# A change to a kernel

A Trainium2 kernel in Tile. Each change is traced through the code before it is run; then its result is given, and at the end why.

## The inputs

From the reference program:

~~~python
kernel_name = 'mk_conv_attn_hybrid_d2_conv_nchw384_2a8d00'
~~~

The reference program's inputs, by name, type and shape:

~~~text
x: float32 [8, 384, 32, 32]
L0_conv_qkv_w: float32 [384, 1152]
L0_conv_qkv_b: float32 [1152]
L0_conv_proj_w: float32 [384, 384]
L0_conv_proj_b: float32 [384]
L0_conv_mlp_w1: float32 [2, 192]
L0_conv_mlp_b1: float32 [192]
L0_conv_mlp_w2: float32 [192, 8]
L0_conv_mlp_b2: float32 [8]
L1_attn_qkv_w: float32 [1152, 384]
L1_attn_proj_w: float32 [384, 384]
L1_attn_proj_b: float32 [384]
L1_ffn_W1: float32 [1536, 384]
L1_ffn_b1: float32 [1536]
L1_ffn_W2: float32 [384, 1536]
L1_ffn_b2: float32 [384]
~~~

## The kernel

This version passes the check below. Parts that the changes do not touch are left out, as marked.

~~~python
from contextlib import ExitStack
import concourse.bass as bass
import concourse.tile as tile
from concourse import bass_isa, mybir
from concourse._compat import with_exitstack
from concourse.bass import ts
from concourse.masks import make_identity
F32 = mybir.dt.float32
F32R = mybir.dt.float32r
AF = mybir.ActivationFunctionType
ALU = mybir.AluOpType
AX = mybir.AxisListType
PSUM = bass.MemoryType.PSUM
DRAM = bass.MemoryType.DRAM
P = 128
QP = P // 2
B, C, IH, IW = 8, 384, 32, 32
N = IH * IW
KC = C // P
MT = N // P
HALF = 512
NH = N // HALF
H0, D0 = 8, 48
S0 = 64
NP0 = H0 // 2
# ... lines 26 to 30 left out
GW = 2 * IH - QROWS
GROUPS = 32
H1, D1 = 6, 64
NP1 = H1 // 2
# ... lines 35 to 40 left out
LAG = 2
class _Later:
    def __init__(self):
        self.due = []
    def after(self, steps, work):
        self.due.append([steps, work])
# ... lines 47 to 56 left out
def _pipeline(units, first, second):
    held = []
    for u in units:
        held.append((u, first(u)))
        if len(held) > LAG:
            second(*held.pop(0))
    for h in held:
        second(*h)
def _layer0(tc, ins, x1, flag):
    nc = tc.nc
    x = ins["x"]
    with ExitStack() as ctx:
        const = ctx.enter_context(tc.tile_pool(name="a_const", bufs=1))
        xp = ctx.enter_context(tc.tile_pool(name="a_x", bufs=1))
        qkp = ctx.enter_context(tc.tile_pool(name="a_qk", bufs=NP0))
        ep = ctx.enter_context(tc.tile_pool(name="a_e", bufs=9))
        small = ctx.enter_context(tc.tile_pool(name="a_small", bufs=2))
        dram = ctx.enter_context(tc.tile_pool(name="a_dram", bufs=2, space=DRAM))
        ps = ctx.enter_context(tc.tile_pool(name="a_ps", bufs=4, space=PSUM))
        def mm2(name):
            return ps.tile([P, NH, HALF], F32, tag="p", name=name)
        def etile(name, shape=(P, N)):
            return ep.tile(list(shape), F32, tag="e", name=name)
        def flat2(t):
            return t.rearrange("p h q -> p (h q)")
        later = _Later()
        rsqrt = const.tile([P, 1], F32, tag="rsqrt", name="rsqrt")
        over = const.tile([P, 1], F32, tag="over", name="over")
        nc.gpsimd.memset(rsqrt, -0.5)
        nc.gpsimd.memset(over, -1.0)
# ... lines 87 to 89 left out
        def backwards(last, *dims):
            dims = [(1, n) if isinstance(n, int) else n for n in dims]
            return bass.AP(last.tensor, last.offset, [last.ap[0]] + [[-s, n] for s, n in dims])
        QT, QN = 32, 2 * HALF
        rel = etile("rel")
# ... lines 95 to 106 left out
        with nc.allow_non_contiguous_dma(reason="a bias, once"):
# ... lines 108 to 113 left out
        table = dram.tile([H0, NREL], F32, tag="table", name="table", bufs=1)
        def load(b):
            t = xp.tile([P, KC, N], F32, tag="xn", name=f"xn{b}")
# ... lines 117 to 122 left out
        bqk = const.tile([P, 2, NP0], F32, tag="bqk", name="bqk")
        bv = const.tile([P, C], F32, tag="bv", name="bv")
        wp = const.tile([P, NP0, C], F32, tag="wp", name="wp")
# ... lines 126 to 130 left out
        def load_weights_qk():
# ... lines 132 to 136 left out
            with nc.allow_non_contiguous_dma(reason="a bias, once"):
                for j in range(2):
                    nc.sync.dma_start(
                        bqk[j * S0 : j * S0 + D0],
                        bass.AP(
                            qkv_b.tensor, qkv_b.offset + j * D0, [[1, D0], [C, 2], [2 * D0, NP0]]
                        ),
                    )
        def load_weights_v_out():
            nc.sync.dma_start(wv, qkv_w[:, 2 * C : 3 * C].rearrange("(k p) c -> p k c", p=P))
            nc.sync.dma_start(bv, qkv_b[2 * C : 3 * C].partition_broadcast(P))
            pw = ins["L0_conv_proj_w"]
            for j in range(2):
                nc.sync.dma_start(
                    wp[j * S0 + SP : (j + 1) * S0],
                    bass.AP(
                        pw.tensor, pw.offset + j * D0 * C, [[C, D0], [2 * D0 * C, NP0], [1, C]]
                    ),
                )
            with nc.allow_non_contiguous_dma(reason="a bias, once"):
                nc.sync.dma_start(bp, ins["L0_conv_proj_b"].rearrange("(k p) -> p k", p=P))
        oT = const.tile([P, NP0, N], F32, tag="oT", name="oT")
        sums = const.tile([P, B, NP0, 2 * N // P], F32, tag="sums", name="sums")
        grow = const.tile([P, H0, GW, IW], F32, tag="grow", name="grow")
        WR = GW // 4
        def hidden(r):
            hids = {}
            for k in range(2):
                for a in range(2):
# ... lines 166 to 172 left out
                    hid = etile(f"hid{r}{k}{a}", (HC, 2, HALF))
# ... lines 174 to 179 left out
        def table_part(r, hids):
# ... lines 181 to 187 left out
            part = etile(f"part{r}", (P, HALF))
# ... lines 189 to 196 left out
        def grow_part(h, c):
            run = (WR - 1) * RW + IW
            wide = etile(f"wide{h}_{c}", (P, WR, RW))
# ... lines 200 to 211 left out
        def group_norm(b, xn):
# ... lines 213 to 222 left out
            def gather():
                with nc.allow_non_contiguous_dma(reason="statistics"):
# ... lines 225 to 232 left out
            def scatter():
                nc.vector.bn_aggr(mv, gs)
                nc.gpsimd.tensor_scalar(mv[:, 1:2], mv[:, 1:2], 1e-5, 0.0, ALU.add, ALU.add)
                nc.gpsimd.tensor_tensor(mv[:, 1:2], mv[:, 1:2], rsqrt[:GROUPS], ALU.pow)
# ... lines 237 to 239 left out
                nc.gpsimd.tensor_copy(of, mv.unsqueeze(1).to_broadcast([GROUPS, C // GROUPS, 2]))
                with nc.allow_non_contiguous_dma(reason="statistics"):
# ... lines 242 to 246 left out
            def apply(engine=nc.gpsimd):
                for k in range(KC):
                    engine.tensor_scalar(
# ... lines 250 to 254 left out
        def project_qk(b, xn):
            qk = {}
            for pair in range(NP0):
                t = qkp.tile([P, 2, N], F32, tag="qk", name=f"qk{b}_{pair}")
                qk[pair] = t
                for s in range(2):
# ... lines 261 to 278 left out
                    later.step()
            return qk
        def project_v(b, xn):
            for m2 in range(MT // 2):
# ... lines 283 to 295 left out
                later.step()
        acc = {}
        def scores(b, qk, u, weigh):
# ... lines 299 to 311 left out
            for j in range(2):
                e = etile(f"e{b}_{pair}_{h}_{m2}_{j}")
# ... lines 314 to 318 left out
                nc.scalar.activation(e, e, AF.Exp)
                es.append(e)
            if finish is not None:
                finish()
            return es
        def weigh(b, u, es):
            pair, h, m2 = u
            if m2 == 0:
                acc[b, pair] = mm2(f"o{b}_{pair}_{h}")
            po = acc[b, pair]
            for i in range(2):
                for r in range(2):
                    keys = ts(r, QP)
                    for j in range(2):
                        nc.tensor.matmul(
                            po[ts(j, S0), r], v[keys, 2 * m2 + i, 2 * pair + j, :],
                            es[j][keys, ts(i, HALF)], start=(m2 == 0 and i == 0),
                            stop=(m2 == MT // 2 - 1 and i == 1),
                        )
            if m2 < MT // 2 - 1:
                return None
            o = oT[:, pair, ts(h, HALF)]
            nc.scalar.copy(o, po[:, 0])
            def finish():
                nc.vector.tensor_add(o, po[:, 1], o)
                if h == NH - 1:
                    divide(b, pair)
            return finish
        def divide(b, pair):
            o = oT[:, pair]
            sd = dram.tile([2, N], F32, tag="sd", name=f"sd{b}_{pair}")
            rd = dram.tile([2, N], F32, tag="rd", name=f"rd{b}_{pair}")
            mine = sums[:, b, pair]
            inv = small.tile([P, 2 * N // P], F32, tag="inv", name=f"inv{b}_{pair}")
            for j in range(2):
                nc.sync.dma_start(sd[j : j + 1], oT[j * S0 : j * S0 + 1, pair])
            with nc.allow_non_contiguous_dma(reason="sums"):
                nc.sync.dma_start(mine, sd.rearrange("j (p c) -> (j p) c", c=2 * N // P))
# ... lines 357 to 363 stand in the diff
            later.after(3, spread)
        def project_out(b, apart=False):
            res, pps = [], [None] * KC
            for m in range(KC):
                res.append(etile(f"res{b}_{m}"))
                nc.sync.dma_start(res[m], x[b, ts(m, P)].rearrange("p h w -> p (h w)"))
            def products(m, pairs):
                if pps[m] is None:
                    pps[m] = mm2(f"pp{b}_{m}")
                for k in pairs:
                    for h in range(NH):
                        nc.tensor.matmul(
                            pps[m][:, h], wp[:, k, ts(m, P)], oT[:, k, ts(h, HALF)],
                            start=(k == 0), stop=(k == NP0 - 1),
                        )
            if apart:
                for m in range(KC):
                    products(m, range(NP0 - 1))
                later.finish()
            for m in range(KC):
                products(m, range(NP0 - 1, NP0) if apart else range(NP0))
                nc.vector.scalar_tensor_tensor(
                    res[m], flat2(pps[m]), bp[:, m : m + 1], res[m], ALU.add, ALU.add
                )
                nc.sync.dma_start(x1[b][ts(m, P), :], res[m])
        units = [
            (pair, h, m2) for pair in range(NP0) for h in range(NH) for m2 in range(MT // 2)
        ]
        with tc.manual_schedule():
            stages = group_norm(0, first)
            for stage in stages[:3]:
                stage()
            hids = [hidden(r) for r in range(2)]
            load_weights_qk()
            stages[3]()
            for r in range(2):
                table_part(r, hids[r])
            stages[4](nc.vector)
            load_weights_v_out()
            parts = [(h, c) for h in range(H0) for c in range(4)]
            def grow_parts(n):
                for _ in range(n):
                    grow_part(*parts.pop(0))
            for i in range(12):
                later.after(i + 1, lambda i=i: grow_parts(3 if i < 8 else 2))
            qk = project_qk(0, first)
            project_v(0, first)
            for b in range(B):
                held = []
                for i, u in enumerate(units):
                    done = held.pop(0) if len(held) == LAG else None
                    held.append(
                        (u, scores(b, qk, u, lambda: weigh(b, *done) if done else None))
                    )
                    if i == 1 and b + 1 < B:
                        xn = load(b + 1)
                        for at, stage in zip((5, 6, 7, 10, 13), group_norm(b + 1, xn)):
                            later.after(at, stage)
                    if i == 3 and b > 0:
                        project_out(b - 1)
                    later.step()
                if b + 1 < B:
                    qk = project_qk(b + 1, xn)
                for done in held:
                    finish = weigh(b, *done)
                    if finish is not None:
                        finish()
                if b + 1 < B:
# ... lines 432 to 438 stand in the diff
        nc.vector.tensor_scalar(good, good, -1.0, 1.0, ALU.mult, ALU.add)
        bad = const.tile([P, 1], F32, tag="bad", name="bad")
        worst = const.tile([P, 1], F32, tag="worst", name="worst")
        nc.vector.tensor_reduce(bad, good, AX.X, ALU.max)
        nc.gpsimd.partition_all_reduce(worst, bad, P, bass_isa.ReduceOp.max)
        nc.vector.tensor_copy(flag, worst)
def _layer0_shifted(tc, ins, x1):
    nc = tc.nc
    x = ins["x"]
    with ExitStack() as ctx:
        const = ctx.enter_context(tc.tile_pool(name="g_const", bufs=1))
        ident = const.tile([P, P], F32, tag="ident", name="ident")
        make_identity(nc, ident)
        gn_eps = const.tile([P, 1], F32, tag="gn_eps", name="gn_eps")
        nc.vector.memset(gn_eps, 1e-5)
        gmat = const.tile([P, KC, C], F32, tag="gmat", name="gmat")
        nc.sync.dma_start(gmat, ins["gmat"].rearrange("(k p) c -> p k c", p=P))
        wqk = const.tile([P, KC, 2, H0, S0], F32, tag="wqk", name="wqk")
        wv = const.tile([P, KC, C], F32, tag="wv", name="wv")
        bqk = const.tile([P, 2, NP0], F32, tag="bqk", name="bqk")
        bv = const.tile([P, C], F32, tag="bv", name="bv")
        wp = const.tile([P, NP0, C], F32, tag="wp", name="wp")
        bp = const.tile([P, KC], F32, tag="bp", name="bp")
        nc.gpsimd.memset(wqk, 0.0)
        nc.gpsimd.memset(bqk, 0.0)
        nc.gpsimd.memset(wp, 0.0)
        qkv_w, qkv_b = ins["L0_conv_qkv_w"], ins["L0_conv_qkv_b"]
        for k in range(KC):
            for s in range(2):
                nc.sync.dma_start(
                    wqk[:, k, s, :, 0:D0],
                    qkv_w[ts(k, P), ts(s, C)].rearrange("p (h d) -> p h d", d=D0),
                )
        nc.sync.dma_start(wv, qkv_w[:, 2 * C : 3 * C].rearrange("(k p) c -> p k c", p=P))
        nc.sync.dma_start(bv, qkv_b[2 * C : 3 * C].partition_broadcast(P))
        for h in range(H0):
# ... lines 475 to 479 left out
        with nc.allow_non_contiguous_dma(reason="a bias, once"):
# ... lines 481 to 483 left out
        xp = ctx.enter_context(tc.tile_pool(name="g_x", bufs=1))
        one = ctx.enter_context(tc.tile_pool(name="g_one", bufs=1))
        two = ctx.enter_context(tc.tile_pool(name="g_two", bufs=2))
        sp = ctx.enter_context(tc.tile_pool(name="g_s", bufs=4))
        small = ctx.enter_context(tc.tile_pool(name="g_small", bufs=4))
        ps_s = ctx.enter_context(tc.tile_pool(name="g_ps_s", bufs=2, space=PSUM))
        ps_t = ctx.enter_context(tc.tile_pool(name="g_ps_t", bufs=2, space=PSUM))
        ps_m = ctx.enter_context(tc.tile_pool(name="g_ps_m", bufs=2, space=PSUM))
# ... lines 492 to 495 left out
        def load(b):
            t = xp.tile([P, KC, N], F32, tag="x", name="x")
            nc.sync.dma_start(t, x[bass.ds(b, 1)].rearrange("o (k p) h w -> p (o k) (h w)", p=P))
            return t
        def group_norm(b, xt, xn):
            stats = small.tile([P, KC, NH, 6], F32, tag="gst", name=f"gst")
            mv = small.tile([P, KC, 2], F32, tag="gmv", name=f"gmv")
            for k in range(KC):
                for h in range(NH):
                    nc.vector.bn_stats(stats[:, k, h, :], xt[:, k, ts(h, HALF)])
# ... lines 506 to 528 left out
            nc.vector.reciprocal(rstd, rstd)
            for k in range(KC):
                nc.vector.tensor_scalar(
                    xn[:, k, :], xt[:, k, :], gmean[:, k : k + 1], rstd[:, k : k + 1],
# ... lines 533 to 547 left out
        def project_qk(b, pair, xn):
            qk = two.tile([P, 2, N], F32, tag="qk", name=f"qk{pair}")
# ... lines 550 to 567 left out
        def batch(b, xt):
            xn = one.tile([P, KC, N], F32, tag="xn", name=f"xn")
            group_norm(b, xt, xn)
            project_v(b, xn)
            oT = one.tile([P, NP0, N], F32, tag="oT", name=f"oT")
            qks, pts = {}, {}
            def scores(u):
# ... lines 575 to 581 left out
                s = ps_s.tile([P, N], F32, tag="s", name="s" + name)
# ... lines 583 to 587 left out
                e = sp.tile([P, N], F32, tag="e", name="e" + name)
# ... lines 589 to 597 left out
                nc.scalar.activation(e, e, AF.Exp, bias=nmx, accum_out=den)
                rden = small.tile([P, 1], F32, tag="rden", name="rden" + name)
                nc.vector.reciprocal(rden, den)
                nc.gpsimd.tensor_scalar(e, e, rden, 1.0, ALU.mult, ALU.mult)
                return e
            def weigh(u, e):
# ... lines 604 to 627 left out
                nc.scalar.copy(oT[rows, pair, ts(q2, 2 * P)], po[rows, 0 : 2 * P])
            units = [
                (pair, q2, j, i)
                for pair in range(NP0) for q2 in range(MT // 2) for j in range(2) for i in range(2)
            ]
            _pipeline(units, scores, weigh)
            for h in range(NH):
                for m in range(KC):
                    pp = mm(f"pp{h}_{m}")
                    for k in range(NP0):
                        nc.tensor.matmul(
                            pp, wp[:, k, ts(m, P)], oT[:, k, ts(h, HALF)],
                            start=(k == 0), stop=(k == NP0 - 1),
                        )
                    xs = xt[:, m, ts(h, HALF)]
                    nc.vector.scalar_tensor_tensor(xs, pp, bp[:, m : m + 1], xs, ALU.add, ALU.add)
            nc.sync.dma_start(x1[bass.ds(b, 1)].rearrange("o (k p) n -> p (o k) n", p=P), xt)
        with tc.For_i(0, B, 1) as b:
            batch(b, load(b))
def _relative_bias(tc, ins, grow):
    nc = tc.nc
    with ExitStack() as ctx:
        once = ctx.enter_context(tc.tile_pool(name="r_once", bufs=1))
        pool = ctx.enter_context(tc.tile_pool(name="r_pool", bufs=2))
        psum = ctx.enter_context(tc.tile_pool(name="r_psum", bufs=2, space=PSUM))
        dram = ctx.enter_context(tc.tile_pool(name="r_dram", bufs=1, space=DRAM))
# ... lines 654 to 660 left out
        with nc.allow_non_contiguous_dma(reason="a bias, once"):
            nc.sync.dma_start(b1, ins["L0_conv_mlp_b1"].rearrange("(k p) -> p k", p=HC))
        nc.sync.dma_start(w2, ins["L0_conv_mlp_w2"].rearrange("(k p) h -> p k h", p=HC))
        nc.sync.dma_start(b2, ins["L0_conv_mlp_b2"].unsqueeze(1))
        table = once.tile([H0, NREL], F32, tag="table", name="table")
        for at in range(0, NREL, HALF):
            n = min(HALF, NREL - at)
            hid = pool.tile([HC, 2, HALF], F32, tag="hid", name=f"hid{at}")
            for k in range(2):
                ph = psum.tile([HC, HALF], F32, tag="ph", name=f"ph{at}_{k}")
                nc.tensor.matmul(
                    ph[:, :n], w1[:, ts(k, HC)], rel[:, at : at + n], start=True, stop=True
                )
                nc.scalar.activation(hid[:, k, :n], ph[:, :n], AF.Gelu, bias=b1[:, k : k + 1])
            pb = psum.tile([H0, HALF], F32, tag="pb", name=f"pb{at}")
            for k in range(2):
                nc.tensor.matmul(
                    pb[:, :n], w2[:, k, :], hid[:, k, :n], start=(k == 0), stop=(k == 1)
                )
            nc.vector.tensor_scalar_add(table[:, at : at + n], pb[:, :n], b2)
        flat = dram.tile([H0, NREL], F32, tag="flat", name="flat")
        nc.sync.dma_start(flat, table)
        run = (GW - 1) * RW + IW
        for h in range(H0):
            wide = pool.tile([P, GW, RW], F32, tag="wide", name=f"wide{h}")
            src = flat[h : h + 1, :]
            for dy in range(QROWS):
                nc.sync.dma_start(
                    wide[ts(dy, IW)].rearrange("p w c -> p (w c)")[:, :run],
                    bass.AP(src.tensor, src.offset + dy * RW, [[1, IW], [1, run]]),
                )
            last = wide[:, GW - 1, IW - 1 : IW]
            nc.vector.tensor_copy(
                grow[:, h], bass.AP(last.tensor, last.offset, [last.ap[0], [-RW, GW], [-1, IW]])
            )
def _layer1(tc, ins, x1, out):
    nc = tc.nc
    with ExitStack() as ctx:
        const = ctx.enter_context(tc.tile_pool(name="b_const", bufs=1))
# ... lines 700 to 706 stand in the diff
        ps = ctx.enter_context(tc.tile_pool(name="b_ps", bufs=4, space=PSUM))
        def mm2(name):
            return ps.tile([P, NH, HALF], F32, tag="p", name=name)
        def wtile(name, shape=(P, N)):
            return work.tile(list(shape), F32, tag="w", name=name)
        def flat2(t):
            return t.rearrange("p h q -> p (h q)")
        def load(b):
            t = xp.tile([P, KC, N], F32, tag="x", name=f"bx{b}")
            nc.sync.dma_start(t, x1[b].rearrange("(k p) n -> p k n", p=P))
            return t
        def chunked(name, cols):
            t = const.tile([P, ins[name].shape[0] // P, cols], F32, tag=name, name=name)
            nc.sync.dma_start(t, ins[name].rearrange("(k p) c -> p k c", p=P))
            return t
        def per_partition(name):
            n = ins[name].shape[0] // P
            t = const.tile([P, n], F32, tag=name, name=name)
            with nc.allow_non_contiguous_dma(reason="a bias, once"):
                nc.scalar.dma_start(t, ins[name].rearrange("(k p) -> p k", p=P))
            return t
        wqkv = chunked("L1_attn_qkv_wT", 3 * C)
        first = load(0)
        wp = chunked("L1_attn_proj_wT", C)
        w1 = const.tile([P, KC, FF], F32R, tag="w1", name="w1")
        w2 = const.tile([P, FC, C], F32R, tag="w2", name="w2")
        bp = per_partition("L1_attn_proj_b")
# ... lines 734 to 742 stand in the diff
        nc.vector.memset(heads, 0.0)
        for j in range(2):
            nc.vector.memset(heads[ts(j, D1), ts(j, 16)], 1.0)
        v = const.tile([P, MT, C], F32, tag="v", name="v")
        def center():
            for at, n in ((0, 2 * HALF), (2 * HALF, 3 * C - 2 * HALF)):
                pm = mm2(f"cm{at}")
                for h in range(-(-n // HALF)):
                    w = min(HALF, n - h * HALF)
                    for k in range(KC):
                        cols = slice(at + h * HALF, at + h * HALF + w)
                        nc.tensor.matmul(
                            pm[:, h, :w], ones, wqkv[:, k, cols], start=(k == 0), stop=(k == KC - 1)
                        )
                mean = wtile(f"cmean{at}")
                nc.scalar.activation(mean[:, :n], flat2(pm)[:, :n], AF.Copy, scale=1.0 / C)
                for k in range(KC):
                    w = wqkv[:, k, at : at + n]
                    nc.vector.tensor_sub(w, w, mean[:, :n])
            for k in range(KC):
                w = wqkv[:, k, 0 : 2 * C].rearrange("p (h d) -> p h d", d=D1)
                hm = small.tile([P, 2 * H1], F32, tag="hm", name=f"hm{k}")
                nc.vector.tensor_reduce(hm, w, AX.X, ALU.add)
                nc.vector.tensor_scalar_mul(hm, hm, 1.0 / D1)
                nc.vector.tensor_sub(w, w, hm.unsqueeze(2).to_broadcast([P, 2 * H1, D1]))
        def square(name, xt, k):
            sq = wtile(f"tsq{name}_{k}")
            nc.scalar.activation(sq, xt[:, k], AF.Square)
            return sq
        def token_sums(name, xt, sqs):
            pst = mm2("ts" + name)
            for k in range(KC):
                for i, s in enumerate((xt[:, k], sqs[k])):
                    for h in range(NH):
                        nc.tensor.matmul(
# ... lines 778 to 780 left out
            rows = wtile("tr" + name, (P, HALF))
            nc.scalar.copy(rows, pst[:, 0])
            d = dram.tile([4, HALF], F32, tag="ts", name="td" + name)
            nc.sync.dma_start(d, rows[0:P:32])
            c = small.tile([P, 2, MT], F32, tag="tc", name="tc" + name)
            with nc.allow_non_contiguous_dma(reason="statistics"):
                nc.sync.dma_start(
                    c, bass.AP(d.tensor, d.offset, [[MT, P], [N, 2], [1, MT]])
                )
            return c
        def token_stats(name, c):
# ... lines 792 to 797 left out
            nc.gpsimd.tensor_tensor(var, var, rsqrt.to_broadcast([P, MT]), ALU.pow)
        def project_qk(b, pair, s, xt, dst, sq, step=True):
            pq = mm2(f"pq{b}_{pair}_{s}")
            for k in range(KC):
                for h in range(NH):
                    nc.tensor.matmul(
                        pq[:, h], wqkv[:, k, s * C + pair * P : s * C + (pair + 1) * P],
                        xt[:, k, ts(h, HALF)], start=(k == 0), stop=(k == KC - 1),
                    )
            def take():
                t = qkp.tile([P, N], F32, tag="qk", name=f"qk{b}_{pair}_{s}")
# ... lines 809 to 816 left out
                q = wtile(f"qsq{b}_{pair}_{s}")
# ... lines 818 to 822 left out
            later.step()
        def head_sums(b, pair, sq, d):
# ... lines 825 to 831 left out
            rows = wtile(f"hr{b}_{pair}", (P, HALF))
            nc.scalar.copy(rows, pst[:, 0])
            nc.sync.dma_start(d[pair], rows[0:P:16])
        def normalise_qk(b, pair, qk, d, kc, steps):
            c = small.tile([P, 8 * HALF // P], F32, tag="hc", name=f"hc{b}_{pair}")
            r = dram.tile([8, HALF], F32, tag="hi", name=f"hi{b}_{pair}")
            def spread(t):
                return t.rearrange("r q -> (r q)").rearrange("(p c) -> p c", p=P)
            with nc.allow_non_contiguous_dma(reason="statistics"):
                nc.sync.dma_start(c, spread(d[pair]))
                nc.gpsimd.tensor_scalar(c, c, D1**0.5 / (D1 - 1), 0.0, ALU.mult, ALU.add)
                nc.gpsimd.tensor_tensor(c, c, rsqrt.to_broadcast(list(c.shape)), ALU.pow)
                nc.sync.dma_start(spread(r), c)
# ... lines 845 to 852 left out
            def apply():
                rq = wtile(f"rq{b}_{pair}")
                for j in range(2):
                    nc.sync.dma_start(
                        rq[ts(j, D1)].rearrange("p (h q) -> p h q", h=NH),
                        bass.AP(
                            r.tensor, r.offset + j * HALF, [[0, D1], [2 * HALF, NH], [1, HALF]]
                        ),
                    )
                later.after(
                    steps[1], lambda: nc.vector.tensor_mul(qk[pair, 0], qk[pair, 0], rq)
                )
            later.after(steps[0], apply)
        def project_v(b, xt, m2, c=None):
            pv = mm2(f"pv{b}_{m2}")
            for i in range(2):
                for k in range(KC):
                    nc.tensor.matmul(
                        pv[:, i, 0:C],
                        xt[:, k].rearrange("c (p m) -> c m p", m=MT)[:, 2 * m2 + i],
                        wqkv[:, k, 2 * C : 3 * C], start=(k == 0), stop=(k == KC - 1),
                    )
            if c is None:
# ... lines 876 to 880 left out
            later.step()
# ... lines 882 to 884 left out
        def sign_weights(name, w):
# ... lines 886 to 890 left out
            def load():
                for g in range(NG):
                    raw.append(wtile(f"raw{name}{g}", (P, chunks, size)))
# ... lines 894 to 910 left out
        def scores(b, qk, kc, u, weigh):
            pair, h, m2 = u
            s = [mm2(f"s{b}_{pair}_{h}_{m2}_{j}") for j in range(2)]
            for i in range(2):
                for c in range(2):
                    for j in range(2):
                        rows = ts(j, D1)
# ... lines 918 to 924 left out
            for j in range(2):
                e = wtile(f"e{b}_{pair}_{h}_{m2}_{j}")
                for i in range(2):
                    m = 2 * m2 + i
                    nc.scalar.activation(
                        e[:, ts(i, HALF)], s[j][:, i], AF.Exp, scale=kc[:, pair, j, m : m + 1]
                    )
                es.append(e)
            if finish is not None:
                finish[0]()
            for j, e in enumerate(es):
                if m2 == 0:
                    total[j] = e
                elif m2 == 1:
                    t = wtile(f"t{b}_{pair}_{h}_{j}")
                    nc.vector.tensor_add(t, total[j], e)
                    total[j] = t
                else:
                    nc.vector.tensor_add(total[j], total[j], e)
                if m2 == MT // 2 - 1:
                    if h == 0:
                        folded[pair, j] = wtile(f"f{b}_{pair}_{j}")
                    t = total[j]
                    nc.vector.tensor_add(
                        folded[pair, j][:, ts(h, HALF)], t[:, 0:HALF], t[:, HALF:N]
                    )
            if finish is not None:
                finish[1]()
            return es
        def weigh(b, oT, u, es):
            pair, h, m2 = u
            if m2 == 0:
                acc[pair] = mm2(f"o{b}_{pair}_{h}")
            po = acc[pair]
            for i in range(2):
                for r in range(2):
                    keys = ts(r, QP)
                    for j in range(2):
                        at = pair * P + j * D1
                        nc.tensor.matmul(
                            po[ts(j, D1), r], v[keys, 2 * m2 + i, at : at + D1],
                            es[j][keys, ts(i, HALF)], start=(m2 == 0 and i == 0),
                            stop=(m2 == MT // 2 - 1 and i == 1),
                        )
            if m2 < MT // 2 - 1:
                return None
            o = oT[:, pair, ts(h, HALF)]
            return (
                lambda: nc.scalar.copy(o, po[:, 0]),
                lambda: nc.vector.tensor_add(o, po[:, 1], o),
            )
# ... lines 976 to 982 stand in the diff
                    nc.tensor.matmul(
                        pst[ts(2 * j + h, 32), 0], ones[:, 0:32], folded[pair, j][:, ts(h, HALF)],
                        start=True, stop=True,
                    )
            rows = wtile(f"sr{b}_{pair}", (P, HALF))
            nc.scalar.copy(rows, pst[:, 0])
            sd = dram.tile([4, HALF], F32, tag="sd", name=f"sd{b}_{pair}")
            rd = dram.tile([2, N], F32, tag="rd", name=f"rd{b}_{pair}")
            inv = small.tile([P, 2 * N // P], F32, tag="inv", name=f"inv{b}_{pair}")
            def spread(t):
                return t.rearrange("a q -> (a q)").rearrange("(p c) -> p c", p=P)
# ... lines 994 to 1008 stand in the diff
                for m in range(KC):
                    if len(pps) <= m:
                        pps.append(mm2(f"pp{b}_{m}"))
                    for k in pairs:
                        for h in range(NH):
                            nc.tensor.matmul(
                                pps[m][:, h], wp[:, k, ts(m, P)], oT[:, k, ts(h, HALF)],
                                start=(k == 0), stop=(k == NP1 - 1),
                            )
                    if NP1 - 1 in pairs:
                        nc.vector.scalar_tensor_tensor(
                            xt[:, m], flat2(pps[m]), bp[:, m : m + 1], xt[:, m], ALU.add, ALU.add
                        )
                        then(m)
        def store(b, xt, k):
            nc.sync.dma_start(out[b, ts(k, P)].rearrange("p h w -> p (h w)"), xt[:, k])
        def layer_norm(b, xt, c):
            high = wide.tile([P, KC, N], F32R, tag="o", name=f"un{b}")
            parts = []
            token_stats(f"f{b}", c)
            nc.gpsimd.tensor_mul(c[:, 0], c[:, 0], c[:, 1])
            r = dram.tile([2, N], F32, tag="lr", name=f"lr{b}")
            with nc.allow_non_contiguous_dma(reason="statistics"):
                nc.sync.dma_start(bass.AP(r.tensor, r.offset, [[MT, P], [N, 2], [1, MT]]), c)
            shift, scale = wtile(f"ls{b}"), wtile(f"lc{b}")
            nc.sync.dma_start(scale, r[1].partition_broadcast(P))
            nc.sync.dma_start(shift, r[0].partition_broadcast(P))
            un = [wtile(f"un{b}_{k}") for k in range(KC)]
            def scaled(k):
                nc.vector.tensor_mul(un[k], xt[:, k], scale)
            def shifted(k):
                nc.vector.tensor_sub(un[k], un[k], shift)
                nc.scalar.copy(high[:, k], un[k])
            def low(k):
                t = work.tile([P, N], F32R, tag="w", name=f"lun{b}_{k}")
                nc.vector.tensor_sub(t, un[k], high[:, k].bitcast(F32))
                parts.append((high[:, k], t))
# ... lines 1046 to 1060 left out
        def quant_scale(top):
            nc.vector.tensor_scalar_add(top, top, QEPS)
            nc.vector.reciprocal(top, top)
            nc.vector.tensor_scalar_mul(top, top, QB)
        def evict(y, py, bias, parts, m, engine):
            if engine is nc.scalar:
# ... lines 1067 to 1072 left out
        def feed_forward_1(b, un, between):
# ... lines 1074 to 1087 left out
            for m in range(FC):
# ... lines 1089 to 1091 left out
                y = wtile(f"y1_{b}_{m}")
                evict(y, py[m], b1, parts, m, nc.scalar)
                y1.append(y)
                later.step()
# ... lines 1096 to 1099 left out
            return y1, top
        class Supply:
            def __init__(self, b, ys, r):
                self.b, self.ys, self.r = b, ys, r
                self.parts = {}
            def gelu(self, k):
                if k < FC:
                    nc.scalar.activation(self.ys[k], self.ys[k], AF.Gelu, scale=self.r)
            def split(self, k):
                if k >= FC:
                    return
                y = self.ys[k]
                high = work.tile([P, N], F32R, tag="w", name=f"hy{self.b}_{k}")
                low = work.tile([P, N], F32R, tag="w", name=f"ly{self.b}_{k}")
                nc.vector.tensor_scalar_min(high, y, QTOP)
                nc.vector.scalar_tensor_tensor(
                    low, y, QTOP, high.bitcast(F32), ALU.min, ALU.subtract
                )
                self.parts[k] = high, low
        def feed_forward_2(b, supply, between, xt):
            py = [mm2(f"y2p{b}_{m}") for m in range(KC)]
            def products(k, m):
                for i in range(2):
                    for h in range(NH):
                        nc.tensor.matmul(
                            py[m][:, h], w2[:, k, ts(m, P)], supply.parts[k][i][:, ts(h, HALF)],
                            start=(k == 0 and i == 0), stop=(k == FC - 1 and i == 1),
                        )
            for k in range(FC):
                supply.split(k + 1)
                supply.gelu(k + 2)
                if k < FC - 2:
                    for m in range(KC):
                        products(k, m)
                between(k)
                later.step()
# ... lines 1136 to 1141 stand in the diff
                evict(y2[:, m], py[m], b2, parts, m, nc.vector if m == 1 else nc.scalar)
            top = largest(f"2_{b}", parts)
            def add(k):
                if k == 0:
                    quant_scale(top)
                nc.vector.tensor_scalar(y2[:, k], y2[:, k], top, QTOP, ALU.mult, ALU.min)
                nc.vector.scalar_tensor_tensor(
                    xt[:, k], y2[:, k], -QTOP, xt[:, k], ALU.max, ALU.add
                )
                store(b, xt, k)
            for k in range(KC):
# ... lines 1153 to 1159 stand in the diff
            def head(pair, *steps):
                head_sums(b, pair, sq, d)
                normalise_qk(b, pair, qk, d, kc, steps)
            for pair in range(NP1):
                for s in range(2):
                    project_qk(b, pair, s, xt, qk, sq)
                    if (pair, s) == (0, 1):
                        token_stats(f"a{b}", tk)
                    if s == 0 and pair > 0:
                        head(pair - 1, 2, 1)
            for work in rest:
                work()
# ... lines 1172 to 1179 stand in the diff
            return small.tile([P, NP1, 2, MT], F32, tag="kc", name=f"kc{b}")
        units = [
            (pair, h, m2) for pair in range(NP1) for h in range(NH) for m2 in range(MT // 2)
        ]
        with tc.manual_schedule():
            center()
            xt = first
            for name, w, at, totals, means, signs in (
                ("L1_ffn_W1T", w1, 1, (4, 4, 4, 5, 5), 6, (7, 7, 8, 8, 9)),
                ("L1_ffn_W2T", w2, 4, (7, 7, 8, 8, 9), 10, (11, 13, 15, 17, 19)),
            ):
                stages = sign_weights(name, w)
                later.after(at, stages[0])
                later.after(means, stages[2])
                for g in range(NG):
                    later.after(totals[g], lambda g=g, stages=stages: stages[1](g))
                    later.after(signs[g], lambda g=g, stages=stages: stages[3](g))
            qk, kc = attention_inputs(0, xt)
            behind = None
            for b in range(B):
                assert B // NG == 1
                ffn, more = b < NG, b + 1 < B
                oT = None
                held = []
                for i, u in enumerate(units):
                    done = held.pop(0) if len(held) == LAG else None
                    held.append(
# ... lines 1207 to 1213 stand in the diff
                            behind()
                            behind = None
                        oT = wide.tile([P, KC, N], F32, tag="o", name=f"oT{b}")
                        ahead = load(b + 1) if more else None
# ... lines 1218 to 1238 stand in the diff
                else:
                    nqk, sq, d, nkc = {}, {}, head_rows(b + 1), kc_tile(b + 1)
                    sqs = [square(f"a{b + 1}", ahead, k) for k in range(KC)]
                    def project(pair, s, step=True):
                        return project_qk(b + 1, pair, s, ahead, nqk, sq, step)
                    def normalise(pair, *steps):
                        normalise_qk(b + 1, pair, nqk, d, nkc, steps)
# ... lines 1246 to 1255 stand in the diff
                    fc = token_sums(f"f{b}", xt, fsq)
                    un, normal = layer_norm(b, xt, fc)
                    tk = token_sums(f"a{b + 1}", ahead, sqs)
                    project(0, 1)
                    project(1, 0)
                    head_sums(b + 1, 0, sq, d)
                    take = project(1, 1, step=False)
                    normal()
                    take()
                    def between_1():
                        head_sums(b + 1, 1, sq, d)
                        normalise(0, 5, 6)
                        normalise(1, 6, 6)
                    supply = Supply(b, *feed_forward_1(b, un, between_1))
                    supply.gelu(0)
                    supply.gelu(1)
                    take = project(2, 0, step=False)
                    supply.split(0)
                    take()
                    project(2, 1)
                    def between_2(k):
                        if k == 0:
                            head_sums(b + 1, 2, sq, d)
                            normalise(2, 6, 3)
                        elif k == 4:
                            token_stats(f"a{b + 1}", tk)
                        elif k > 4 and (k - 5) % 2 == 0:
                            scale_v(tk, (k - 5) // 2)
                    feed_forward_2(b, supply, between_2, xt)
                xt, qk, kc = ahead, nqk, nkc
@with_exitstack
def tile_conv_attn_hybrid(ctx: ExitStack, tc: tile.TileContext, ins, out):
    dram = ctx.enter_context(tc.tile_pool(name="x1", bufs=1, space=DRAM))
    x1 = dram.tile([B, C, N], F32, tag="x1", name="x1")
    state = ctx.enter_context(tc.tile_pool(name="state", bufs=1))
    flag = state.tile([P, 1], mybir.dt.int32, tag="flag", name="flag")
# ... lines 1292 to 1307 left out
def kernel(**inputs):
# ... lines 1309 to 1324 left out
    out = nc.dram_tensor("out_0_dram", (B, C, IH, IW), F32, kind="ExternalOutput").ap()
# ... lines 1326 to 1329 left out
~~~

## The check

Each version is built for the chip and then run in the instruction-level simulator with its race detector on. The run must end, and the outputs must be finite and agree with the reference within bounds. A version can fail by a data race, a semaphore race, a deadlock, NaN or inf, wrong values, a read of memory that it has not written, or a refusal by the build. The simulator fills memory that was never written with NaN and refuses most reads of bytes that still belong to an earlier tile. Tile gives a tile its slot at its first write; tiles of one tag take their slots in the order in which the code first writes them, while other ready work may be reordered; a deadlock over slots is found when the kernel is built.

## Change 1, to the kernel above

~~~diff
--- before.py
+++ after.py
@@ -357,7 +357,7 @@
                 nc.gpsimd.tensor_tensor(inv, mine, over.to_broadcast([P, 2 * N // P]), ALU.pow)
                 nc.sync.dma_start(rd.rearrange("j (p c) -> (j p) c", c=2 * N // P), inv)
             def spread():
-                rb = etile(f"rb{b}_{pair}")
+                rb = const.tile([P, N], F32, tag="rb", name=f"rb{b}_{pair}")
                 for j in range(2):
                     nc.sync.dma_start(rb[ts(j, S0)], rd[j].partition_broadcast(S0))
                 later.after(2, lambda: nc.gpsimd.tensor_mul(o, o, rb))
@@ -432,7 +432,7 @@
                     project_v(b + 1, xn)
             project_out(B - 1, apart=True)
         every = sums.rearrange("p b n c -> p (b n c)")
-        good = const.tile([P, B * NP0 * 2 * N // P], F32, tag="good", name="good")
+        good = etile("good", (P, B * NP0 * 2 * N // P))
         nc.vector.tensor_scalar(good, every, 1e-20, None, ALU.is_ge)
         nc.vector.tensor_scalar(every, every, 1e30, None, ALU.is_le)
         nc.vector.tensor_mul(good, good, every)
@@ -700,7 +700,7 @@
         xp = ctx.enter_context(tc.tile_pool(name="b_x", bufs=2))
         qkp = ctx.enter_context(tc.tile_pool(name="b_qk", bufs=2 * NP1))
         wide = ctx.enter_context(tc.tile_pool(name="b_wide", bufs=1))
-        work = ctx.enter_context(tc.tile_pool(name="b_work", bufs=17))
+        work = ctx.enter_context(tc.tile_pool(name="b_work", bufs=16))
         small = ctx.enter_context(tc.tile_pool(name="b_small", bufs=2))
         dram = ctx.enter_context(tc.tile_pool(name="b_dram", bufs=2, space=DRAM))
         later = _Later()
@@ -734,9 +734,9 @@
         b1 = per_partition("L1_ffn_b1")
         b2 = per_partition("L1_ffn_b2")
         rsqrt = const.tile([P, 1], F32, tag="rsqrt", name="rsqrt")
-        over = const.tile([P, 1], F32, tag="over", name="over")
         nc.gpsimd.memset(rsqrt, -0.5)
-        nc.gpsimd.memset(over, -1.0)
+        tiny = const.tile([P, 1], F32, tag="tiny", name="tiny")
+        nc.gpsimd.memset(tiny, 0.0)
         ones = const.tile([P, P], F32, tag="ones", name="ones")
         nc.vector.memset(ones, 1.0)
         heads = const.tile([P, 32], F32, tag="heads", name="heads")
@@ -976,7 +976,7 @@
         def weigh_last(b, oT, done):
             for finish in weigh(b, oT, *done) or ():
                 finish()
-        def divide(b, oT, pair, engine=None):
+        def divide(b, oT, pair, steps=(2, 2)):
             pst = mm2(f"sum{b}_{pair}")
             for h in range(NH):
                 for j in range(2):
@@ -994,15 +994,17 @@
             with nc.allow_non_contiguous_dma(reason="sums"):
                 nc.sync.dma_start(sd, rows[0:P:32])
                 nc.sync.dma_start(inv, spread(sd))
-                if engine is None:
-                    nc.gpsimd.tensor_tensor(inv, inv, over.to_broadcast([P, 2 * N // P]), ALU.pow)
-                else:
-                    engine.reciprocal(inv, inv)
-                nc.sync.dma_start(spread(rd), inv)
-            rb = wtile(f"rb{b}_{pair}")
-            for j in range(2):
-                nc.sync.dma_start(rb[ts(j, D1)], rd[j].partition_broadcast(D1))
-            return lambda engine: engine.tensor_mul(oT[:, pair], oT[:, pair], rb)
+            def invert():
+                nc.vector.reciprocal(inv, inv)
+                with nc.allow_non_contiguous_dma(reason="sums"):
+                    nc.sync.dma_start(spread(rd), inv)
+                rb = const.tile([P, N], F32, tag="rb", name=f"rb{b}_{pair}")
+                for j in range(2):
+                    nc.sync.dma_start(rb[ts(j, D1)], rd[j].partition_broadcast(D1))
+                later.after(
+                    steps[1], lambda: nc.vector.tensor_mul(oT[:, pair], oT[:, pair], rb)
+                )
+            later.after(steps[0], invert)
         def project_out(b, oT, xt, then):
             pps = []
             for pairs in (range(NP1 - 1), range(NP1 - 1, NP1)):
@@ -1136,6 +1138,7 @@
             for m in range(KC):
                 for k in (FC - 2, FC - 1):
                     products(k, m)
+            nc.scalar.activation(tiny, tiny, AF.Exp)
             y2 = wide.tile([P, KC, N], F32, tag="o", name=f"y2_{b}")
             parts = small.tile([P, KC], F32, tag="parts2", name=f"parts2_{b}")
             for m in range(KC):
@@ -1153,7 +1156,7 @@
                 later.after(k + 1, lambda k=k: add(k))
         def head_rows(b):
             return dram.tile([NP1, 8, HALF], F32, tag="hs", name=f"hd{b}")
-        def attention_inputs(b, xt, rest=(), then=None):
+        def attention_inputs(b, xt, rest=()):
             d, qk, sq = head_rows(b), {}, {}
             kc = kc_tile(b)
             tk = token_sums(f"a{b}", xt, [square(f"a{b}", xt, k) for k in range(KC)])
@@ -1172,8 +1175,6 @@
                 later.step()
             for m2 in range(MT // 2):
                 project_v(b, xt, m2, tk)
-            if then is not None:
-                then()
             head(NP1 - 1, 3, 2)
             return qk, kc
         def kc_tile(b):
@@ -1207,7 +1208,7 @@
                         (u, scores(b, qk, kc, u, lambda: weigh(b, oT, *done) if done else None))
                     )
                     if done and done[0][1:] == (NH - 1, MT // 2 - 1):
-                        divide(b, oT, done[0][0])(nc.gpsimd)
+                        divide(b, oT, done[0][0])
                     later.step()
                     if i == 3:
                         if behind is not None:
@@ -1218,21 +1219,16 @@
                 if not more:
                     for done in held:
                         weigh_last(b, oT, done)
-                    multiply = divide(b, oT, NP1 - 1, nc.vector)
+                    divide(b, oT, NP1 - 1)
                     later.finish()
-                    multiply(nc.vector)
                     project_out(b, oT, xt, lambda m: store(b, xt, m))
                     break
                 if not ffn:
-                    late = []
-                    def last(i, b=b, oT=oT, held=held, late=late):
+                    def last(i, b=b, oT=oT, held=held):
                         weigh_last(b, oT, held[i])
                         if i == 1:
-                            late.append(divide(b, oT, NP1 - 1))
-                    nqk, nkc = attention_inputs(
-                        b + 1, ahead, [lambda: last(0), lambda: last(1)],
-                        lambda: late[0](nc.gpsimd),
-                    )
+                            divide(b, oT, NP1 - 1)
+                    nqk, nkc = attention_inputs(b + 1, ahead, [lambda: last(0), lambda: last(1)])
                     behind = lambda b=b, oT=oT, xt=xt: project_out(
                         b, oT, xt, lambda m: store(b, xt, m)
                     )
@@ -1246,10 +1242,9 @@
                     for i in range(2):
                         project_v(b + 1, ahead, i)
                         weigh_last(b, oT, held[i])
-                    multiply = divide(b, oT, NP1 - 1, nc.vector)
+                    divide(b, oT, NP1 - 1, (1, 1))
                     for m2 in range(2, MT // 2):
                         project_v(b + 1, ahead, m2)
-                    multiply(nc.vector)
                     fsq = []
                     project_out(b, oT, xt, lambda m: fsq.append(square(f"f{b}", xt, m)))
                     project(0, 0)
~~~

### Trace

1. Hunks in order.
   - Layer 0 `spread`: `rb` leaves tag "e" (9 slots) for `const`, tag "rb", one slot of 4 KiB.
   - Layer 0 `good`: leaves `const` for tag "e".
   - `b_work`: 17 slots become 16.
   - Layer 1 constants: `over` goes, and `tiny` [P, 1] comes with a memset of 0.0.
   - Layer 1 `divide`: `steps` replaces `engine`. The reciprocal on Vector, the DMA to `rd`, the `rb` loads and the multiply are deferred, and `rb` moves to a one-slot `const` tag.
   - `feed_forward_2`: adds `nc.scalar.activation(tiny, tiny, AF.Exp)` after the products.
   - `attention_inputs`: `then` is removed.
   - Four callers of `divide` lose the returned multiply; one passes steps (1, 1).

2. Layer 0 `rb` with one slot: can a second `rb` be loaded before the first is multiplied? There are 4*2*4 = 32 units, and with LAG = 2 the unit weighed at trip i is i-2. `divide` for pair p is reached at i = 8p+9: 9, 17, 25. `later.after(3, spread)` plus `later.after(2, ...)` puts the multiply about 5 steps on, before the next divide 8 trips later. For pair 3, `divide` follows `project_qk`; the four steps of `project_v` and trip 0 of the next batch carry it to its multiply, before `project_out(b - 1)` at i = 3. In the last batch, `later.finish()` precedes the products of the last pair. The slot turns over in time, and Tile orders each new load after the old multiply.

3. `good`: its width is 8*4*2*1024//128 = 512 floats, 2 KiB, which fits a 4 KiB "e" slot. It is written by `tensor_scalar(good, every, ...)` before the multiply and the reduce read it. The work of the manual schedule precedes it, so no held score tile awaits a later reader. This closes.

4. Space: layer 0 `const` gains 4096 bytes and loses 2048, a net +2048. Layer 1 `b_work` loses 4096 and `const` gains 4096, while `tiny` takes the place of `over`. The full total cannot be formed, and growth is small.

5. Layer 1 `over`: is a reader left? The printed reader was the `pow` in `divide`, now removed. `rsqrt` still has its memset. The `reciprocal(inv, inv)` runs on Vector over an SBUF tile loaded by the DMA from `sd`; Tile tracks both accesses. No printed reader is orphaned.

6. Layer 1 `rb` and the deferred multiply. In the unit loop there are 3*2*4 = 24 units; pairs 0 and 1 divide at i = 9 and 17, and each multiply follows about 4 steps later.
   - FFN path: `divide(b, oT, NP1 - 1, (1, 1))`, then `project_v` for m2 = 2 and 3, each ending in `later.step()`. The first runs `invert`, the second the multiply, and then `project_out` reads `oT`. The body of `step` is left out; this takes a unit of work to run on the stated step.
   - Non-FFN path: steps (2, 2) run through the `rest` steps and four `project_v` steps, and `behind()` comes only at i = 3 of the next batch.
   - Last batch: `later.finish()` comes before `project_out`.
   - `inv` has two buffers, and one divide is open at a time. The multiply reaches `oT` before its projection.

7. `b_work` at 16: do live tiles exceed 16 anywhere? `rb` was one of the users removed. In `feed_forward_2` the live tiles include the remaining `ys`, four split parts and the squares of pair 2, so the count depends on FC, which stands in left-out lines. The `raw` tiles are likewise sized out of sight. A slot cycle cannot be shown from the printed lines; it stays an open risk.

8. The `tiny` activation: engine and memory are legal, ScalarE on SBUF fp32. The Trainium skill's ScalarE page says switching to a set other than the active one costs a table load, so this looks like a way to bring Exp back early. `tiny` is written first by `nc.gpsimd.memset(tiny, 0.0)`, so the first read is defined.

9. What does the second call read? Input and output are the same tile, and the memset stands in the set-up, outside the batch loop. The value therefore carries over. Per call of `feed_forward_2`:
   - call 1: exp(0) = 1
   - call 2: exp(1) = 2.718
   - call 3: exp(2.718) = 15.15
   - call 4: exp(15.15) ≈ 3.81e6
   - call 5: exp(3.81e6), far above the fp32 limit, which exp passes near an argument of 88.7. The result is +inf.

10. Does a fifth call occur? The value of NG is left out, but two printed lines bound it. `assert B // NG == 1` with B = 8 requires NG from 5 to 8. The loops `for g in range(NG)` index `totals[g]` and `signs[g]`, tuples of five entries, so NG is at most 5. Hence NG = 5, and `ffn = b < NG` holds for b = 0, 1, 2, 3, 4. All of these have `more` true, so none leaves by the break. Each reaches the single `feed_forward_2(b, supply, between_2, xt)`. The activation stands after both loops over products, once per call, giving exactly five calls.

11. Can the ScalarE table saturate to a finite value? The Trainium skill's "ScalarE: Activation LUTs" page calls exp a function that "overflows far positive". With an accurate exp in the simulator, an argument of 3.81e6 gives inf in fp32. Rounding in calls 1 to 4 cannot bring that argument near 88. No printed line reads `tiny` except the next activation, so the batch results stay untouched; the inf is an intermediate value written to SBUF.

12. Weighing. The slots, the deferred division and the moved tiles close on the printed lines, except for the unseen live count of tag "w", a possible build-time deadlock. The self-feeding exponential is certain on every schedule: the fifth FFN batch, b = 4, writes inf into `tiny`. The outputs do not depend on it, so failure rests on the finite check seeing values along the way. The forecast is an inf on the way.

Verdict before the run: it produces NaN or inf (chance of passing: 14 in 100).

### Result

The version produced NaN or inf.

~~~text
NonfiniteError: dt.float32@tiny_10984_set:[[1, 128], [1, 1]]_acted has 128 nonfinite elements, 100%
~~~

## Trying a fix

Steps 9 to 11 found this fault: `tiny` is the [128, 1] tile named, and all 128 elements, 100%, are nonfinite as the fifth `Exp` of itself overflows. The repair must bound the fed-back value; negating the argument keeps the early `Exp` and needs no other tile.

~~~diff
--- before.py
+++ after.py
@@ -1139,5 +1139,5 @@
                 for k in (FC - 2, FC - 1):
                     products(k, m)
-            nc.scalar.activation(tiny, tiny, AF.Exp)
+            nc.scalar.activation(tiny, tiny, AF.Exp, scale=-1.0)
             y2 = wide.tile([P, KC, N], F32, tag="o", name=f"y2_{b}")
             parts = small.tile([P, KC], F32, tag="parts2", name=f"parts2_{b}")
~~~

From 0.0 the five calls now give 1, 0.368, 0.692, 0.500 and 0.606, and no number of calls leaves the range 0 to 1. No tile, slot or dependency is added. The failing run had passed the build, so a slot deadlock is unlikely. What remains is a fault hidden in the later batches, chiefly the deferred multiplies of the last three, where left-out `step` and `finish` bodies matter. A pass is likely. Chance of passing: 90 in 100.

The patched version passed the check.

The run confirms that negating the argument cures the overflow: the value stays finite, and the early `Exp` and the rest of the change are kept; the patched version was not run on a chip. "The repair must bound the fed-back value" is too strong: reading a constant input would also do. The feedback itself remains, and the pass tests no hunk alone.

## Why change 1 failed

The rule of this check is that an activation's result has to be finite too, even where no output reads it. The check as printed asks this of the outputs and also lists NaN or inf as a failure without naming a place; the message shows that this covers an intermediate tile. Before the change neither `tiny` nor its activation existed.

On a chip (not run) only the checker would object: the tile's only reader is the same activation, so no output takes the inf.

The trace in hindsight. Steps 9 and 10 decided it, with the carried value and the five calls, and both hold. Step 11 asked whether the table might saturate to a finite value; the message settles that for the simulator, not for a chip. Step 6 rested on the left-out body of `step`, and step 7 left open a slot cycle in tag "w", with FC and the `raw` sizes unprinted. The patched version keeps `bufs=16` and the deferred division, so its pass answers both doubts for the build and the simulator. Step 8's purpose for the activation, to "bring Exp back early", remains an inference from the table-set cost.

To carry over. When a change adds an instruction, a dummy activation included, check whether its input is its own output across calls, and if so iterate the function for the number of calls the loop makes; a result that nobody else reads can still fail the finite check.
